# A change to a kernel

A Trainium2 kernel in raw Bass. Each change is traced through the code before it is run; then its result is given, and at the end why.

## The inputs

From the reference program:

~~~python
kernel_name = 'mk_conv_preact_d2_conv_nhwc384_65f3d7'
~~~

The reference program's inputs, by name, type and shape:

~~~text
x: float32 [8, 64, 64, 384]
L0_conv_W_in: float32 [384, 1580]
L0_conv_W_conv: float32 [3, 3, 1, 800]
L0_conv_b_conv: float32 [800]
L0_conv_dt_bias: float32 [12]
L0_conv_A_log: float32 [12]
L0_conv_D_param: float32 [12]
L0_conv_gamma: float32 [768]
L0_conv_beta: float32 [768]
L0_conv_W_out: float32 [768, 384]
~~~

## The kernel

This version passes the check below. Parts that the changes do not touch are left out, as marked.

~~~python
from contextlib import ExitStack
import numpy as np
import concourse.bass as bass
from concourse import mybir
F32 = mybir.dt.float32
F32R = mybir.dt.float32r
ALU = mybir.AluOpType
ACT = mybir.ActivationFunctionType
P = 128
NB, H, W, C = 8, 64, 64, 384
KC = C // P
HEADS, HD, NS = 12, 64, 16
DI = HEADS * HD
ZC = DI // P
XC = ZC + 1
C_AT = 32
ROWS = 8
TT = ROWS * W
TILES = H // ROWS
SUBS = TT // P
NSUB = TILES * SUBS
HG = 4
NG = HEADS // HG
HB = DI // 2
TAPS = 9
# ... lines 26 to 31 stand in the diff
WIN_W, WIN_C = 5, 20
HALF = TT // 2
EPS = 1e-5
LOG_TERMS = 8
NORMS = 2 * KC
SP_STEPS = 12 + LOG_TERMS
GN_STEPS = 10
FIRST_POOL = (2, 3)
FIRST_STEPS = len(FIRST_POOL) * (2 * TAPS - 1)
START = 4
TINY = float(np.finfo(np.float32).tiny)
AHEAD = WIN_C - WIN_C // 2 - 1
# ... lines 44 to 50 stand in the diff
    return v if isinstance(v, int) else e.snap(v)
def walk_scan(e, gb, slot):
    slot(0, 0, 0, first=True)
    with e.Fori(0, TILES // 2 - 1) as pair:
        t0 = e.snap(pair * 2)
        for k in range(1, 2 * SUBS + 1):
            slot(t0 + k // SUBS, (k // SUBS) % 2, k % SUBS)
    for k in range(1, 2 * SUBS):
        t = TILES - 2 + k // SUBS
        slot(t, t % 2, k % SUBS, left=TILES - 1 - t)
# ... lines 61 to 70 left out
def build(nc, A):
    with ExitStack() as ctx:
        def sb(name, *shape, dtype=F32):
            return ctx.enter_context(nc.sbuf_tensor(name, list(shape), dtype))
        def sem(name):
            return ctx.enter_context(nc.semaphore(name))
        w_xbc = sb("w_xbc", P, KC, XC * P)
        w_z = sb("w_z", P, KC, DI)
        w_dt = sb("w_dt", P, KC, HEADS)
# ... lines 80 to 86 stand in the diff
        after = sb("after", P, P)
        ones = sb("ones", P, P)
        ident = sb("ident", P, P)
        to_group = sb("to_group", P, KC, GROUPS)
        from_group = sb("from_group", GROUPS, C)
# ... lines 92 to 98 stand in the diff
        stats = sb("stats", P, KC, 2 * TILES, 6)
        mean_var = sb("mean_var", P, KC, 2)
        g_mean = sb("g_mean", P, KC)
        g_tmp = sb("g_tmp", P, KC)
        g_var = sb("g_var", P, KC)
        g_rstd = sb("g_rstd", P, KC)
        g_red = sb("g_red", GROUPS, 2)
        dt = sb("dt", P, NSUB * HEADS)
        a_dt = sb("a_dt", P, NSUB * HEADS)
        e_from = sb("e_from", P, NSUB * HEADS)
        e_to = sb("e_to", P, NSUB * HEADS)
        e_all = sb("e_all", P, NSUB * HEADS)
        a_hi = sb("a_hi", P, NSUB * HEADS, dtype=F32R)
        a_lo = sb("a_lo", P, NSUB * HEADS)
        cb = sb("cb", P, XC, ROWS + 2, W + 2)
        xs = sb("xs", P, 2, XC, TT)
        ct = sb("ct", NS, 2, TT)
        gate = sb("gate", P, 2, ZC, HALF)
        xres = sb("xres", P, 2, KC, HALF)
        a_tri = sb("a_tri", P, NG, 2, HG * P, dtype=F32R)
# ... lines 119 to 124 stand in the diff
        y = sb("y", P, DI)
        sp0, sp1, sp2 = a_lo, y[:, 0:NSUB * HEADS], y[:, NSUB * HEADS:2 * NSUB * HEADS]
        state = sb("state", NS, DI)
        ln_st = sb("ln_st", P, 2, 6)
        ln_mv = sb("ln_mv", P, 2)
        ln_vm = sb("ln_vm", P, 2)
        ln_rs = sb("ln_rs", P, 2)
        aff = sb("aff", P, ZC, P)
# ... lines 133 to 137 left out
        xs_flat = xs[:].rearrange("p u c n -> p (u c n)")
        def dt_rows(n):
            return xs[0:HEADS, 1, n % 4]
# ... lines 141 to 145 left out
        tr = ctx.enter_context(nc.psum_tensor("tr", [P, 2, 512], F32))
        ring = [ctx.enter_context(nc.psum_tensor(f"ring{i}", [P, 512], F32)) for i in range(2)]
        yp = ctx.enter_context(nc.psum_tensor("yp", [P, 2, 512], F32))
        def l1_num(i):
            return ring[0][:] if i % 2 == 0 else yp[:, 0]
        def l1_den(i):
            return ring[1][:] if i % 2 == 0 else yp[:, 1]
        s_const, s_setup = sem("consts_loaded"), sem("setup_done")
        s_half, s_expa = sem("minus_half_ready"), sem("exp_a_ready")
        s_x = sem("x_loaded")
        s_res = [sem(f"residual_loaded{h}") for h in range(2)]
        s_out = [sem(f"out_stored{i}") for i in range(SUBS)]
        s_xst = sem("x_stats")
        s_gp, s_gv, s_gr = sem("gn_summed"), sem("gn_step"), sem("gn_rstd")
        s_norm, s_zero = sem("x_normalised"), sem("image_zeroed")
        s_dtm, s_dtc = sem("dt_rows_projected"), sem("dt_rows_stored")
        s_dtp, s_sp, s_dte, s_sum, s_exps = (
            sem(n) for n in ("dt_transposed", "softplus_step", "dt_exp", "a_summed", "decays_ready"))
        s_r0p, s_r0 = sem("row0_projected"), sem("row0_stored")
        s_xbc, s_ev = sem("xbc_projected"), sem("xbc_stored")
        s_tap, s_silu = sem("conv_tap"), sem("silu_done")
        s_z, s_zev = sem("z_projected"), sem("z_stored")
# ... lines 168 to 173 stand in the diff
        s_yr, s_yst, s_var, s_rs, s_yn = sem("y_ready"), sem("y_stats"), sem("y_var"), sem("y_rstd"), sem("y_normed")
        s_ynt, s_aff, s_g = sem("y_transposed"), sem("y_scaled"), sem("gated")
        s_lx, s_lc = sem("l1_x_ready"), sem("l1_copy_ready")
        s_lt, s_la, s_lw, s_lb, s_lq = (
            sem(n) for n in ("l1_transposed", "l1_squares", "l1_box_w", "l1_box_read", "l1_box_c"))
        s_ls, s_lr, s_lbase, s_lo = sem("l1_step"), sem("l1_x1_read"), sem("l1_terms"), sem("l1_out")
        s_first = sem("conv_first_tile_step")
        block = ctx.enter_context(nc.Block())
        @block.sync
# ... lines 183 to 189 stand in the diff
                e.dma_start(bufs[name][:], A[name]).then_inc(s_const, 16)
            def load(g, t):
                at = t * TT if isinstance(t, int) else e.snap(t * TT)
                e.dma_start(xb[:, :, bass.ds(at, TT)], A["x"][bass.ds(g, 1)].rearrange("g p k n -> (g p) k n")
                            ).then_inc(s_x, 16)
            def image(gb, more):
                def slot(t, u, i, first=False, left=TILES):
                    g = at_(e, gb + t)
                    if i < 2:
                        e.wait_ge(s_xtr, START + g * SUBS + i + 1)
                        e.dma_start(xres[:, i], A["x"][bass.ds(g, 1), :, :, i * HALF:(i + 1) * HALF]
                                    .rearrange("g p k n -> (g p) k n")).then_inc(s_res[i], 16)
                walk_scan(e, gb, slot)
                with e.Fori(0, TILES) as t:
                    g = at_(e, gb + t)
                    if more:
                        e.wait_ge(s_lx, START + g + 1)
                        e.wait_ge(s_lc, START + g + 1)
                        load(e.snap(g + TILES), t)
                    for i in range(SUBS):
                        e.wait_ge(s_lo, START + g * SUBS + i + 1)
                        e.dma_start(A["out"][bass.ds(g, 1), i * P:(i + 1) * P].rearrange("g p c -> (g p) c"),
# ... lines 212 to 221 left out
        def _(e):
            for counted in (s_xe, s_rs, s_lo):
                e.sem_inc(counted, START)
# ... lines 225 to 229 left out
            def ln_root(sp):
                e.wait_ge(s_var, sp + 1)
                e.wait_ge(s_yn, START + sp)
                e.tensor_tensor(ln_rs[:, 0:1], ln_vm[:, 0:1], minus_half[:, 0:1], ALU.pow).then_inc(s_rs, 1)
                e.wait_ge(s_rs, START + sp * 2 + 1)
                e.tensor_tensor(ln_rs[:, 1:2], ln_vm[:, 1:2], ln_rs[:, 0:1], ALU.mult).then_inc(s_rs, 1)
            e.wait_ge(s_const, 16 * len(CONSTS))
            with e.Fori(0, NB) as b:
# ... lines 238 to 247 left out
                for c in FIRST_POOL:
                    e.wait_ge(s_ev, START + (gb * XC + c + 1) * 2)
                    acc = xs[:, 0, c].rearrange("p (r w) -> p r w", w=W)
                    for tap in range(TAPS):
                        src = cb[:, c, tap // 3:ROWS + tap // 3, tap % 3:tap % 3 + W]
                        weight = w_conv[:, c, tap:tap + 1].unsqueeze(2).to_broadcast([P, ROWS, W])
                        first_step(e.tensor_tensor(product if tap else acc, src, weight, ALU.mult))
                        if tap:
                            first_step(e.tensor_tensor(acc, acc, product, ALU.add))
# ... lines 257 to 259 left out
                def slot(t, u, i, first=False, left=TILES):
                    s = e.snap((gb + t) * SUBS + i)
                    at = e.snap((t * SUBS + i) * HEADS) if not isinstance(t, int) else (t * SUBS + i) * HEADS
                    e.wait_ge(s_d, START + s * NG)
                    for j in range(NG):
                        for part, src in enumerate((a_hi[:].bitcast(F32), a_lo[:])):
                            a = src[:, bass.ds(at + j * HG, HG)]
# ... lines 267 to 280 stand in the diff
                    e.tensor_tensor(sv, sv, e_all[0:NS, bass.ds(at, HEADS)].unsqueeze(2).to_broadcast([NS, HEADS, HD]),
                                    ALU.mult).then_inc(s_ss, 1)
                walk_scan(e, gb, slot)
                ln_root(e.snap((gb + TILES) * SUBS - 1))
                root(e.snap(b * 2 + 1))
                def l1_add(q, g, i):
                    e.wait_ge(s_ls, START + q * 3 + 3)
                    e.wait_ge(s_lr, START + q + 1)
                    e.wait_ge(s_lo, START + q)
                    e.tensor_tensor(total, ratio[:, i % 2], x1_t[:, i % 2], ALU.add).then_inc(s_lbase, 1)
# ... lines 291 to 293 left out
                    e.tensor_tensor(out_b[:, i], total, no_den, ALU.add).then_inc(s_lo, 1)
# ... lines 295 to 299 left out
                end = e.snap(gb + TILES)
# ... lines 301 to 303 left out
        def _(e):
            for counted in (s_d, s_sn, s_y, s_yoff, s_ynt, s_op, s_lq, s_lt):
                e.sem_inc(counted, START)
# ... lines 307 to 318 left out
            def in_proj(gx, tx, c):
                e.wait_ge(s_ev, START + (gx * XC + c) * 2)
# ... lines 321 to 324 left out
            def z_proj(gx, tx, h, q, outs):
                e.wait_ge(s_zev, START + gx * 6 + h * 3 + q)
                e.wait_ge(s_oev, START + outs)
# ... lines 328 to 332 left out
            def out_proj(gx, h, q, gated, zs):
                e.wait_ge(s_g, START + gated)
                e.wait_ge(s_zev, START + zs)
                e.wait_ge(s_oev, START + gx * 4 + h * 2 + q)
# ... lines 337 to 341 left out
            def y_transpose(sp):
                e.wait_ge(s_yn, START + sp + 1)
# ... lines 344 to 346 left out
            e.wait_ge(s_const, 16 * len(CONSTS))
            with e.Fori(0, NB) as b:
# ... lines 349 to 360 left out
                def dt_transpose(n):
                    for i in range(SUBS):
                        at = (n * SUBS + i) * HEADS
# ... lines 364 to 379 left out
                for mask, bank in ((upto, yp[:, 0]), (after, yp[:, 1]), (ones, ring[0][:])):
                    e.matmul(bank[:, 0:NSUB * HEADS], mask[:], a_dt[:], start=True, stop=True).then_inc(s_sum, 1)
# ... lines 382 to 387 left out
                def slot(t, u, i, first=False, left=TILES):
                    g = at_(e, gb + t)
                    s = e.snap(g * SUBS + i)
                    tok = slice(i * P, (i + 1) * P)
                    off, chunks = IN_PROJ[i]
                    chunks = chunks if off <= left else ()
                    e.wait_ge(s_silu, (g + 1) * SPT)
                    e.wait_ge(s_xtr, START + s)
                    if first:
                        e.wait_ge(s_r0, b + 1)
                        e.wait_ge(s_exps, b * 3 + 3)
                    else:
                        e.wait_ge(s_aff, START + s - 1)
                    for c in range(ZC):
                        e.transpose(tr[:, c // KC, (c % KC) * P:(c % KC + 1) * P], xs[:, u, c, tok], ident[:])
                    e.transpose(tr[:, 1, HB:HB + NS], xs[0:NS, u, ZC, tok], ident[0:NS, 0:NS])
                    e.matmul(tr[:, 0, HB:HB + P], xs[0:NS, u, ZC, tok], ct[:, u, tok],
                             start=True, stop=True).then_inc(s_xt, 1)
# ... lines 406 to 409 left out
                    if i == 3 and left:
                        z_proj(e.snap(g + 1), e.snap(t + 1), 0, 0, g * 4 + 2)
                    for j in range(NG):
                        if j == 0:
# ... lines 414 to 419 stand in the diff
                        e.wait_ge(s_at, (s * NG + j) * 2 + 2)
                        for part in range(2):
                            mm = e.matmul(ring[j % 2][:], after_r[:], a_tri[:, j, part], start=(part == 0),
                                          stop=(part == 1))
                        mm.then_inc(s_d, 1)
# ... lines 425 to 441 stand in the diff
                        e.wait_ge(s_zero, b + 1)
                    for n in range(2):
                        e.wait_ge(s_e, s * NG + n + 2)
                        e.matmul(ring[1 - n][:, 0:HB], ct[:, u, tok], state[:, n * HB:(n + 1) * HB],
# ... lines 446 to 448 left out
                    if i == 3 and left:
                        z_proj(e.snap(g + 1), e.snap(t + 1), 0, 1, g * 4 + 2)
                    e.wait_ge(s_xe, START + s + 1)
                    for n in range(2):
                        e.wait_ge(s_t1, s * 2 + n + 1)
                        e.matmul(ring[1 - n][0:NS, 0:HB], b_tok[:, i % 2], x_end[:, n * HB:(n + 1) * HB],
                                 start=True, stop=True).then_inc(s_sn, 1)
                    if i == 1:
                        z_proj(g, t, 1, 2, g * 4)
                    if i == 3 and left:
                        z_proj(e.snap(g + 1), e.snap(t + 1), 0, 2, g * 4 + 2)
                    for q in range(2):
                        if i == 0 and not first:
# ... lines 462 to 465 left out
                end = e.snap(gb + TILES)
# ... lines 467 to 470 left out
                def l1_stage1(q, u, i):
                    e.wait_ge(s_la, START + q * 2)
# ... lines 473 to 475 left out
                def l1_stage2(q, i):
                    e.wait_ge(s_la, START + q * 2 + 2)
                    e.wait_ge(s_lb, START + q * 2)
# ... lines 479 to 483 left out
                def l1_stage3(q, i):
                    e.wait_ge(s_lb, START + q * 2 + 2)
                    e.wait_ge(s_ls, START + q * 3 - 3)
                    for src, bank in ((qw, l1_den(i)), (s2, l1_num(i))):
                        for k in range(KC):
                            mm = e.matmul(bank[:, BAND_LO[k]:BAND_HI[k]], src[:, i % 2, k * P:(k + 1) * P],
                                          band_c[:, k, 0:BAND_HI[k] - BAND_LO[k]], start=(k == 0), stop=(k == KC - 1),
                                          skip_group_check=True)
                    e.wait_ge(s_lr, START + q)
                    for k in range(KC):
                        mm = e.transpose(pb[1][:, k * P:(k + 1) * P], x1c[:, k, i * P:(i + 1) * P], ident[:])
                    mm.then_inc(s_lq, 1)
                def l1_slot(t, u, i, stages=3, last=False):
                    g = at_(e, gb + t)
                    q = e.snap(g * SUBS + i)
                    if i == 0:
                        e.wait_ge(s_lx, START + g + 1)
# ... lines 501 to 503 left out
                    if stages > 2:
                        if i == 2:
                            e.wait_ge(s_lc, START + g + 1)
                        l1_stage3(e.snap(q - 2), (i - 2) % SUBS)
                walk_layer1(e, l1_slot)
                q = e.snap(end * SUBS)
                l1_stage2(e.snap(q - 1), SUBS - 1)
                l1_stage3(e.snap(q - 2), SUBS - 2)
# ... lines 512 to 518 stand in the diff
            def store_xbc(gx, c, halo):
                if halo:
                    e.wait_ge(s_tap, (gx - 1) * TPT + (c // 2 + 1) * TPP)
                    act(cb[:, c, 0:2, :], cb[:, c, ROWS:ROWS + 2, :], ACT.Copy).then_inc(s_ev, 1)
                    e.wait_ge(s_ev, START + (gx * XC + c) * 2 + 1)
                e.wait_ge(s_xbc, gx * XC + c + 1)
                act(cb[:, c, 2:ROWS + 2, 1:W + 1], pb[0][:].rearrange("p (r w) -> p r w", w=W), ACT.Copy
                    ).then_inc(s_ev, 1 if halo else 2)
            def silu(gx, u, c):
                e.wait_ge(s_tap, gx * TPT + (c // 2 + 1) * TPP)
                if c < ZC:
                    act(xs[:, u, c], xs[:, u, c], ACT.Silu, bias=b_conv[:, c:c + 1]).then_inc(s_silu, 1)
                else:
                    act(ct[:, u], xs[C_AT:C_AT + NS, u, c], ACT.Silu, bias=b_conv[C_AT:C_AT + NS, c:c + 1]).then_inc(s_silu, 1)
                    act(xs[0:NS, u, c], xs[0:NS, u, c], ACT.Silu, bias=b_conv[0:NS, c:c + 1]).then_inc(s_silu, 1)
            def silu_z(gx, h, q, free):
# ... lines 535 to 543 stand in the diff
                for c in range(ZC):
                    a = act(aff[:, c], tr[:, c // KC, (c % KC) * P:(c % KC + 1) * P], ACT.Identity,
                            bias=chan[:, 1, c:c + 1], scale=chan[:, 0, c:c + 1])
                a.then_inc(s_aff, 1)
            e.wait_ge(s_const, 16 * len(CONSTS))
            act(neg_a[:], neg_a[:], ACT.Exp).then_inc(s_expa, 1)
            with e.Fori(0, NB) as b:
# ... lines 551 to 553 left out
                act(cb[:, :, 1, 1:W + 1], tr[:, 0, 0:XC * W].rearrange("p (c w) -> p c w", w=W), ACT.Copy).then_inc(s_r0, 1)
# ... lines 555 to 557 left out
                for n in range(TILES):
# ... lines 559 to 561 left out
                    act(dt_rows(n), yp[0:HEADS, n % 2], ACT.Copy).then_inc(s_dtc, 1)
# ... lines 563 to 565 left out
                for n, (dst, src) in enumerate(((e_from, yp[:, 0]), (e_to, yp[:, 1]), (e_all, ring[0][:]))):
                    e.wait_ge(s_sum, b * 3 + n + 1)
                    act(dst[:], src[:, 0:NSUB * HEADS], ACT.Exp).then_inc(s_exps, 1)
# ... lines 569 to 578 left out
                e.wait_ge(s_first, (b + 1) * FIRST_STEPS)
                for c in range(2, XC):
                    silu(gb, 0, c)
                def slot(t, u, i, first=False, left=TILES):
                    g = at_(e, gb + t)
# ... lines 584 to 591 stand in the diff
                        act(mix[:, j], ring[j % 2][:], ACT.Exp).then_inc(s_e, 1)
                        if j == 0 and chunks:
                            store_xbc(e.snap(g + off), chunks[0], True)
                    if not first:
# ... lines 596 to 600 left out
                    if i == 3 and left:
                        silu_z(e.snap(g + 1), 0, 0, g * 4 + 2)
                    if left:
# ... lines 604 to 607 left out
                    for q in range(1, 3):
                        if i == 1:
                            silu_z(g, 1, q, g * 4)
                        if i == 3 and left:
# ... lines 612 to 618 stand in the diff
                    e.wait_ge(s_lt, START + q + 1)
                    act(xg_t[:, i % 2], pb[0][:, 0:C], ACT.Copy).then_inc(s_la, 1)
                    act(sq_t[:, i % 2], pb[0][:, 0:C], ACT.Square).then_inc(s_la, 1)
                def l1_boxes(q, i):
                    e.wait_ge(s_lw, q + 1)
                    act(s2[:, i % 2], tr[:, 0, 0:C], ACT.Square).then_inc(s_lb, 1)
                    act(qw[:, i % 2], tr[:, 1, 0:C], ACT.Copy).then_inc(s_lb, 1)
                def l1_x1(q, i):
                    e.wait_ge(s_lq, START + q + 1)
                    e.wait_ge(s_lo, START + q - 1)
                    act(x1_t[:, i % 2], pb[1][:, 0:C], ACT.Copy).then_inc(s_lr, 1)
                def l1_slot(t, u, i, stages=3, last=False):
# ... lines 631 to 637 left out
                    if i == 1:
                        e.wait_ge(s_lq, START + g * SUBS)
                        at = e.snap(t * TT) if not isinstance(t, int) else t * TT
                        act(x1c, xb[:, :, bass.ds(at, TT)], ACT.Copy).then_inc(s_lc, 1)
                walk_layer1(e, l1_slot)
                l1_boxes(e.snap(end * SUBS - 1), SUBS - 1)
                for i in (SUBS - 2, SUBS - 1):
# ... lines 645 to 651 stand in the diff
                e.memset(g_red[:], 0.0)
                for k in range(KC):
                    e.bn_aggr(mean_var[:, k], stats[:, k, 0:entries].rearrange("p n s -> p (n s)")).then_inc(s_gv, 1)
                e.wait_ge(s_gp, n * 4 + 1)
                e.tensor_scalar(g_red[:, 0:1], yp[0:GROUPS, 0, 0:1], 1.0 / GC, None, ALU.mult).then_inc(s_gv, 1)
                e.wait_ge(s_gp, n * 4 + 2)
                e.tensor_copy(g_mean[:], yp[:, 1, 0:KC]).then_inc(s_gv, 1)
                e.wait_ge(s_gv, at + 5)
                e.tensor_tensor(g_tmp[:], mean_var[:, :, 0], g_mean[:], ALU.subtract).then_inc(s_gv, 1)
                e.wait_ge(s_gv, at + 6)
                e.tensor_tensor(g_tmp[:], g_tmp[:], g_tmp[:], ALU.mult).then_inc(s_gv, 1)
                e.wait_ge(s_gv, at + 7)
                e.tensor_tensor(g_tmp[:], g_tmp[:], mean_var[:, :, 1], ALU.add).then_inc(s_gv, 1)
                e.wait_ge(s_gp, n * 4 + 3)
                e.tensor_scalar(g_red[:, 1:2], yp[0:GROUPS, 0, 1:2], 1.0 / GC, None, ALU.mult).then_inc(s_gv, 1)
                e.wait_ge(s_gp, n * 4 + 4)
                e.tensor_scalar(g_var[:], yp[:, 1, KC:2 * KC], EPS, None, ALU.add).then_inc(s_gv, 1)
            def conv(gx, u, pair, lo, hi):
                at = gx * TPT + pair * TPP
                for n in range(lo, hi):
                    tap, side = n // 2, n % 2
                    if 2 * pair + 1 < XC:
                        c, r0, r1 = 2 * pair + side, 0, ROWS
                    else:
                        c, r0, r1 = 2 * pair, side * ROWS // 2, (side + 1) * ROWS // 2
                    dy, dx = tap // 3, tap % 3
                    src = cb[:, c, r0 + dy:r1 + dy, dx:dx + W]
                    acc = xs[:, u, c, r0 * W:r1 * W].rearrange("p (r w) -> p r w", w=W)
                    if tap == 0:
                        if side == 0 or 2 * pair + 1 < XC:
                            e.wait_ge(s_ev, START + (gx * XC + c + 1) * 2)
                        ins = e.tensor_scalar(acc, src, w_conv[:, c, 0:1], None, ALU.mult)
                    else:
                        e.wait_ge(s_tap, at + n - 1)
# ... lines 686 to 691 stand in the diff
                e.wait_ge(s_zev, START + gx * 6 + h * 3 + 3)
                v = gate[:, h, :, (i % 2) * P:(i % 2 + 1) * P]
                e.tensor_tensor(v, v, aff[:], ALU.mult).then_inc(s_g, 1)
            def add_out(gx, tx, h, q):
# ... lines 696 to 698 left out
                at = tx * TT + h * HALF
                at = e.snap(at) if not isinstance(at, int) else at
                for n, m in enumerate(ms):
                    ins = e.tensor_tensor(xb[:, m, bass.ds(at, HALF)], pb[1][:, n * HALF:(n + 1) * HALF],
                                          xres[:, h, m], ALU.add)
                ins.then_inc(s_oev, 1)
                e.wait_ge(s_oev, START + gx * 4 + h * 2 + q + 1)
                entry = tx * 2 + h
                entry = e.snap(entry) if not isinstance(entry, int) else entry
                for m in ms:
                    e.bn_stats(stats[:, m, bass.ds(entry, 1)].rearrange("p a s -> p (a s)"), xb[:, m, bass.ds(at, HALF)]).then_inc(s_x1st, 1)
# ... lines 710 to 721 stand in the diff
                e.memset(cb[:, :, 0, :], 0.0)
                e.memset(state[:], 0.0).then_inc(s_zero, 1)
                e.wait_ge(s_x, (b + 1) * 16 * TILES)
                for t in range(TILES):
# ... lines 726 to 731 left out
                for lo, hi in ((0, 2 * TT), (2 * TT, H * W)):
                    for k in range(KC):
                        v = xb[:, k, lo:hi]
                        e.tensor_scalar(v, v, g_mean[:, k:k + 1], g_rstd[:, k:k + 1], ALU.subtract, ALU.mult
# ... lines 736 to 738 left out
                conv(gb, 0, 0, 0, TPP)
                at = e.snap(b * SP_STEPS)
                steps = [0]
                def step(ins):
                    steps[0] += 1
                    ins.then_inc(s_sp, 1)
                    e.wait_ge(s_sp, at + steps[0])
                def heads(v):
                    return v[:].unsqueeze(1).to_broadcast([P, NSUB, HEADS])
                def by_head(v):
                    return v[:].rearrange("p (n h) -> p n h", h=HEADS)
# ... lines 750 to 755 left out
                step(e.tensor_scalar(sp2, sp0[:], 2.0, None, ALU.add))
                step(e.reciprocal(sp2, sp2))
                step(e.tensor_tensor(sp0[:], sp0[:], sp2, ALU.mult))
                step(e.tensor_tensor(sp2, sp0[:], sp0[:], ALU.mult))
                step(e.tensor_scalar(dt[:], sp2, 1.0 / (2 * LOG_TERMS + 1), None, ALU.mult))
                for n in range(LOG_TERMS - 1, 0, -1):
                    step(e.scalar_tensor_tensor(out=dt[:], in0=dt[:], scalar=1.0 / (2 * n + 1), in1=sp2,
                                                op0=ALU.add, op1=ALU.mult))
                step(e.scalar_tensor_tensor(out=dt[:], in0=dt[:], scalar=1.0, in1=sp0[:], op0=ALU.add, op1=ALU.mult))
                step(e.scalar_tensor_tensor(out=dt[:], in0=dt[:], scalar=2.0, in1=sp1, op0=ALU.mult, op1=ALU.add))
                step(e.tensor_tensor(by_head(a_dt), by_head(dt), heads(neg_a), ALU.mult))
# ... lines 767 to 769 left out
                for pair in range(1, PAIRS):
                    if 2 * pair in FIRST_POOL:
                        e.wait_ge(s_tap, gb * TPT + pair * TPP)
                        e.sem_inc(s_tap, TPP)
                    else:
                        conv(gb, 0, pair, 0, TPP)
                def slot(t, u, i, first=False, left=TILES):
# ... lines 777 to 798 stand in the diff
                        e.wait_ge(s_e, s * NG + j + 1)
                        v = mix[:, j].rearrange("p (h l) -> p h l", h=HG)
                        e.tensor_tensor(v, v, bc_m[:].unsqueeze(1).to_broadcast([P, HG, P]), ALU.mult).then_inc(s_m, 1)
# ... lines 802 to 808 stand in the diff
                                        ring[1 - n][:, 0:HB].rearrange("p (h d) -> p h d", d=HD),
# ... lines 810 to 841 stand in the diff
                e.wait_ge(s_x1st, end * 2 * KC)
                n1 = e.snap(b * 2 + 1)
                gn_steps(n1, 2 * TILES)
                e.wait_ge(s_gr, n1 + 1)
                def l1_norm(t, u):
                    at = e.snap(t * TT) if not isinstance(t, int) else t * TT
                    for k in range(KC):
                        ins = e.tensor_scalar(xg[u][:, k], xb[:, k, bass.ds(at, TT)], g_mean[:, k:k + 1], g_rstd[:, k:k + 1],
                                              ALU.subtract, ALU.mult)
                    ins.then_inc(s_lx, 1)
                def l1_ratio(q, g, i):
                    e.wait_ge(s_lq, START + q + 1)
                    e.wait_ge(s_lo, START + q - 1)
                    e.tensor_scalar(den[:, i % 2], l1_den(i)[:, 0:C], TINY, None, ALU.max).then_inc(s_ls, 1)
                    e.wait_ge(s_ls, START + q * 3 + 1)
                    e.reciprocal(rec, den[:, i % 2]).then_inc(s_ls, 1)
                    e.wait_ge(s_ls, START + q * 3 + 2)
                    e.tensor_tensor(ratio[:, i % 2], l1_num(i)[:, 0:C], rec, ALU.mult).then_inc(s_ls, 1)
# ... lines 860 to 869 left out
                l1_ratio(e.snap(end * SUBS - 2), last, SUBS - 2)
                l1_ratio(e.snap(end * SUBS - 1), last, SUBS - 1)
def layout(x, w_in, w_conv, b_conv, dt_bias, a_log, d_param, gamma, beta, w_out):
    f = np.float32
    def by_partition(a, k):
        return np.ascontiguousarray(np.moveaxis(a.reshape(k, P, *a.shape[1:]), 0, 1))
    xbc = np.zeros((C, XC * P), f)
    xbc[:, 0:DI + NS] = w_in[:, DI:2 * DI + NS]
    xbc[:, DI + C_AT:DI + C_AT + NS] = w_in[:, 2 * DI + NS:2 * DI + 2 * NS]
    wc, bc = np.zeros((XC * P, TAPS), f), np.zeros((XC * P,), f)
    taps = w_conv.reshape(TAPS, -1).T
# ... lines 881 to 887 stand in the diff
    lo, hi = WIN_W // 2, WIN_W - WIN_W // 2 - 1
    band_w = ((k // W == m // W) & (k >= m - lo) & (k <= m + hi)).astype(f)
    count = band_w.sum(0, keepdims=True)
    lo, hi = WIN_C // 2, WIN_C - WIN_C // 2 - 1
    band = ((ch[:, None] >= ch[None, :] - lo) & (ch[:, None] <= ch[None, :] + hi)).astype(f)
    band_c = np.zeros((P, KC, BANDC), f)
    for n in range(KC):
        band_c[:, n, 0:BAND_HI[n] - BAND_LO[n]] = band[n * P:(n + 1) * P, BAND_LO[n]:BAND_HI[n]]
    xt = x.reshape(NB * TILES, TT, KC, P).transpose(0, 3, 2, 1)
    return {
        "x": np.ascontiguousarray(xt),
        "w_xbc": by_partition(xbc, KC), "w_z": by_partition(w_in[:, 0:DI], KC),
# ... lines 900 to 906 stand in the diff
    }
def kernel(x, L0_conv_W_in, L0_conv_W_conv, L0_conv_b_conv, L0_conv_dt_bias, L0_conv_A_log, L0_conv_D_param,
           L0_conv_gamma, L0_conv_beta, L0_conv_W_out):
    import concourse.bacc as bacc
    from concourse.bass_utils import run_bass_kernel_spmd
    arrays = layout(*(np.asarray(v) for v in (
# ... lines 913 to 920 left out
    return r.results[0]["out"].reshape(NB, H, W, C)
~~~

## The check

Each version is built for the chip and then run in the instruction-level simulator with its race detector on. The run must end, and the outputs must be finite and agree with the reference within bounds. A version can fail by a data race, a semaphore race, a deadlock, NaN or inf, wrong values, a read of memory that it has not written, or a refusal by the build. The simulator fills memory that was never written with NaN and refuses most reads of bytes that still belong to an earlier tile. The race detector takes semaphore waits and drains, with what follows from them, as order. Queue order serves between TensorE's matmuls and transposes, except in the row-tile case below; on another engine it does not order a compute instruction's write after an earlier compute instruction's read, whatever the distance. It also counts as data races, when nothing orders them, two engines on one PSUM bank and 32-partition quadrant, reads included; two matmuls from different row tiles of one tiling mode into one bank and quadrant; and two Pool instructions in which different Q7 cores both read or both write the same 16 partitions, the cores being counted from each operand's start partition. A wait on an engine's compute instruction covers its earlier compute instructions. Most reads of SBUF or PSUM bytes last written under another tensor's name are refused, padding included.

## Change 1, to the kernel above

~~~diff
--- before.py
+++ after.py
@@ -26,6 +26,7 @@
 PAIRS = (XC + 1) // 2
 TPP = 2 * TAPS
 TPT = PAIRS * TPP
+CONV_CUTS = [(2, 8, 8, 10), (2, 8, 12, 14), (2, 8, 8, 10), (2, 8, 12, 14)]
 SPT = XC + 1
 GROUPS = 32
 GC = C // GROUPS
@@ -44,7 +45,7 @@
 BAND_LO = [0, P - AHEAD, 2 * P - AHEAD]
 BAND_HI = [P + WIN_C // 2, 2 * P + WIN_C // 2, C]
 BANDC = max(h - l for l, h in zip(BAND_LO, BAND_HI))
-CONSTS = ["w_xbc", "w_z", "w_dt", "w_out", "w_conv", "b_conv", "chan", "dt_bias", "neg_a", "upto", "after", "ones",
+CONSTS = ["w_xbc", "w_z", "w_dt", "w_out", "w_conv", "b_conv", "chan", "d_heads", "dt_bias", "neg_a", "upto", "after", "ones",
           "ident", "to_group", "from_group", "band_w", "band_wn", "band_c"]
 IN_PROJ = [(1, (2, 3)), (1, (4, 5)), (1, (6,)), (2, (0, 1))]
 def at_(e, v):
@@ -80,7 +81,8 @@
         w_out = sb("w_out", P, ZC, C)
         w_conv = sb("w_conv", P, XC, TAPS)
         b_conv = sb("b_conv", P, XC)
-        chan = sb("chan", P, 3, ZC)
+        chan = sb("chan", P, 2, ZC)
+        d_heads = sb("d_heads", P, HEADS)
         dt_bias = sb("dt_bias", P, HEADS)
         neg_a = sb("neg_a", P, HEADS)
         upto = sb("upto", P, P)
@@ -92,7 +94,6 @@
         band_w = sb("band_w", P, P)
         band_wn = sb("band_wn", P, P)
         band_c = sb("band_c", P, KC, BANDC)
-        diag_d = sb("diag_d", P, ZC, P)
         minus_half = sb("minus_half", P, KC)
         after_r = sb("after_r", P, P, dtype=F32R)
         xb = sb("xb", P, KC, (H + 1) * W)
@@ -119,6 +120,7 @@
         mix = sb("mix", P, NG, HG * P)
         bc_m = sb("bc_m", P, P)
         b_tok = sb("b_tok", P, 2, NS)
+        x_tok = sb("x_tok", P, DI)
         xd = sb("xd", P, 2, DI)
         x_dt, x_end = xd[:, 0], xd[:, 1]
         y_in = sb("y_in", P, DI)
@@ -168,6 +170,7 @@
         s_op, s_oev = sem("out_projected"), sem("out_added")
         s_x1st = sem("x1_stats")
         s_xt, s_xtr = sem("x_transposed"), sem("x_transposed_read")
+        s_xc, s_xdt, s_dx, s_yi = sem("x_copied"), sem("x_dt_ready"), sem("d_x_ready"), sem("y_terms_added")
         s_at, s_d, s_e, s_m = sem("a_tri_ready"), sem("decay_summed"), sem("decay_ready"), sem("mix_ready")
         s_y, s_yoff, s_t1 = sem("y_summed"), sem("y_of_state"), sem("y_of_state_read")
         s_xe, s_sn, s_ss, s_sa = sem("x_end_ready"), sem("state_product"), sem("state_scaled"), sem("state_added")
@@ -183,7 +186,7 @@
         def _(e):
             for counted in (*s_out,):
                 e.sem_inc(counted, START)
-            bufs = dict(w_xbc=w_xbc, w_z=w_z, w_dt=w_dt, w_out=w_out, w_conv=w_conv, b_conv=b_conv, chan=chan,
+            bufs = dict(w_xbc=w_xbc, w_z=w_z, w_dt=w_dt, w_out=w_out, w_conv=w_conv, b_conv=b_conv, chan=chan, d_heads=d_heads,
                         dt_bias=dt_bias, neg_a=neg_a, upto=upto, after=after, ones=ones, ident=ident,
                         to_group=to_group, from_group=from_group, band_w=band_w, band_wn=band_wn, band_c=band_c)
             for name in CONSTS:
@@ -267,14 +270,20 @@
                             e.tensor_tensor(a_tri[:, j, part].rearrange("p (h l) -> p h l", h=HG),
                                             a.unsqueeze(2).to_broadcast([P, HG, P]),
                                             upto[:].unsqueeze(1).to_broadcast([P, HG, P]), ALU.mult).then_inc(s_at, 1)
-                    if not first:
-                        ln_root(e.snap(s - 1))
-                    e.wait_ge(s_xtr, START + s + 1)
+                        if j == 1 and not first:
+                            ln_root(e.snap(s - 1))
+                    def by_head(out, in_, factor):
+                        return e.tensor_tensor(out.rearrange("p (h d) -> p h d", h=HEADS),
+                                               in_.rearrange("p (h d) -> p h d", h=HEADS),
+                                               factor.unsqueeze(2).to_broadcast([P, HEADS, HD]), ALU.mult)
+                    e.wait_ge(s_xc, s + 1)
+                    e.wait_ge(s_y, START + s)
+                    e.wait_ge(s_xe, START + s)
+                    by_head(x_dt, x_tok[:], dt[:, bass.ds(at, HEADS)]).then_inc(s_xdt, 1)
+                    e.wait_ge(s_xdt, s + 1)
                     e.wait_ge(s_sn, START + s * 2)
-                    e.tensor_tensor(x_end[:].rearrange("p (h d) -> p h d", h=HEADS),
-                                    x_dt[:].rearrange("p (h d) -> p h d", h=HEADS),
-                                    e_to[:, bass.ds(at, HEADS)].unsqueeze(2).to_broadcast([P, HEADS, HD]),
-                                    ALU.mult).then_inc(s_xe, 1)
+                    by_head(x_end, x_dt, e_to[:, bass.ds(at, HEADS)]).then_inc(s_xe, 1)
+                    by_head(x_tok[:], x_tok[:], d_heads[:]).then_inc(s_dx, 1)
                     e.wait_ge(s_yoff, START + s * 2 + 2)
                     e.wait_ge(s_sa, START + s * 2)
                     sv = state[:].rearrange("p (h d) -> p h d", h=HEADS)
@@ -414,6 +423,7 @@
                             e.wait_ge(s_sa, START + s * 2)
                         if j == 2:
                             if not first:
+                                e.wait_ge(s_xc, s + 1)
                                 e.wait_ge(s_xtr, START + s + 1)
                                 y_transpose(e.snap(s - 1))
                             e.wait_ge(s_e, s * NG + 1)
@@ -425,17 +435,14 @@
                     if len(chunks) > 1:
                         in_proj(e.snap(g + off), e.snap(t + off), chunks[1])
                     e.wait_ge(s_yr, START + s)
-                    e.wait_ge(s_xtr, START + s + 1)
-                    for c in range(ZC):
-                        e.matmul(yp[:, c // KC, (c % KC) * P:(c % KC + 1) * P], xs[:, u, c, tok], diag_d[:, c],
-                                 start=(c % KC == 0), stop=False, skip_group_check=True)
+                    e.wait_ge(s_xdt, s + 1)
                     for h in range(HEADS):
                         if h % HG == 0:
                             e.wait_ge(s_m, s * NG + h // HG + 1)
                         at = (h % (HEADS // 2)) * HD
                         mm = e.matmul(yp[:, h // (HEADS // 2), at:at + HD],
                                       mix[:, h // HG, (h % HG) * P:(h % HG + 1) * P],
-                                      x_dt[:, h * HD:(h + 1) * HD], start=False,
+                                      x_dt[:, h * HD:(h + 1) * HD], start=(h % (HEADS // 2) == 0),
                                       stop=(h % (HEADS // 2) == HEADS // 2 - 1), skip_group_check=True)
                     mm.then_inc(s_y, 1)
                     if first:
@@ -512,7 +519,7 @@
                 l1_stage3(e.snap(q - 1), SUBS - 1)
         @block.scalar
         def _(e):
-            for counted in (s_lc, s_yn, s_ev, s_zev, s_aff, s_la, s_lb, s_lr):
+            for counted in (s_lc, s_ev, s_zev, s_aff, s_la, s_lb, s_lr):
                 e.sem_inc(counted, START)
             def act(out, in_, func, **kw):
                 return e.activation(out, in_, func, **kw)
@@ -535,9 +542,6 @@
                 e.wait_ge(s_op, START + free)
                 e.wait_ge(s_z, gx * 6 + h * 3 + q + 1)
                 act(gate[:, h, 2 * q:2 * q + 2].rearrange("p c n -> p (c n)"), pb[1][:], ACT.Silu).then_inc(s_zev, 1)
-            def y_norm(sp):
-                e.wait_ge(s_rs, START + sp * 2 + 2)
-                act(y[:], y[:], ACT.Identity, bias=ln_rs[:, 1:2], scale=ln_rs[:, 0:1]).then_inc(s_yn, 1)
             def y_scale(sp):
                 e.wait_ge(s_ynt, START + sp + 1)
                 e.wait_ge(s_g, START + sp)
@@ -584,8 +588,9 @@
                     s = e.snap(g * SUBS + i)
                     off, chunks = IN_PROJ[i]
                     chunks = chunks if off <= left else ()
-                    if not first:
-                        y_norm(e.snap(s - 1))
+                    e.wait_ge(s_xtr, START + s + 1)
+                    e.wait_ge(s_yi, START + s)
+                    act(x_tok[:].rearrange("p (n c) -> p n c", n=2), tr[:, :, 0:HB], ACT.Copy).then_inc(s_xc, 1)
                     e.wait_ge(s_y, START + s)
                     for j in range(NG):
                         e.wait_ge(s_d, START + s * NG + j + 1)
@@ -612,7 +617,6 @@
                             silu_z(e.snap(g + 1), 0, q, g * 4 + 2)
                 walk_scan(e, gb, slot)
                 end = e.snap(gb + TILES)
-                y_norm(e.snap(end * SUBS - 1))
                 y_scale(e.snap(end * SUBS - 1))
                 e.wait_ge(s_gr, b * 2 + 2)
                 def l1_squares(q, i):
@@ -645,7 +649,7 @@
                     l1_x1(e.snap((end - 1) * SUBS + i), i)
         @block.vector
         def _(e):
-            for counted in (s_lx, s_ls, s_sa, s_xtr, s_oev, s_g, s_yr):
+            for counted in (s_lx, s_ls, s_sa, s_xtr, s_oev, s_g, s_yr, s_yi, s_yn):
                 e.sem_inc(counted, START)
             def gn_steps(n, entries):
                 at = n * GN_STEPS
@@ -686,6 +690,9 @@
                         ins = e.scalar_tensor_tensor(out=acc, in0=src, scalar=w_conv[:, c, tap:tap + 1], in1=acc,
                                                      op0=ALU.mult, op1=ALU.add)
                     ins.then_inc(s_tap, 1)
+            def y_norm(sp):
+                e.wait_ge(s_rs, START + sp * 2 + 2)
+                e.tensor_scalar(y[:], y[:], ln_rs[:, 0:1], ln_rs[:, 1:2], ALU.mult, ALU.add).then_inc(s_yn, 1)
             def gate_rows(sp, gx, i):
                 h = i // 2
                 e.wait_ge(s_aff, START + sp + 1)
@@ -710,12 +717,10 @@
             e.memset(cb[:], 0.0)
             e.memset(xb[:, :, H * W:(H + 1) * W], 0.0).then_inc(s_setup, 1)
             e.wait_ge(s_const, 16 * len(CONSTS))
-            for c in range(ZC):
-                e.tensor_scalar(diag_d[:, c], ident[:], chan[:, 2, c:c + 1], None, ALU.mult).then_inc(s_setup, 1)
             e.wait_ge(s_expa, 1)
             e.tensor_copy(after_r[:], after[:]).then_inc(s_setup, 1)
             e.tensor_scalar(neg_a[:], neg_a[:], -1.0, None, ALU.mult).then_inc(s_setup, 1)
-            e.wait_ge(s_setup, ZC + 3)
+            e.wait_ge(s_setup, 3)
             with e.Fori(0, NB) as b:
                 gb = e.snap(b * TILES)
                 e.wait_ge(s_yoff, START + gb * SUBS * 2)
@@ -777,22 +782,19 @@
                     g = at_(e, gb + t)
                     s = e.snap(g * SUBS + i)
                     at = e.snap((t * SUBS + i) * HEADS) if not isinstance(t, int) else (t * SUBS + i) * HEADS
+                    cuts = CONV_CUTS[i]
                     e.wait_ge(s_xt, s + 1)
-                    e.wait_ge(s_y, START + s)
-                    e.wait_ge(s_xe, START + s)
-                    dtv = dt[:, bass.ds(at, HEADS)]
-                    for n in range(2):
-                        e.tensor_tensor(x_dt[:, n * HB:(n + 1) * HB].rearrange("p (h d) -> p h d", d=HD),
-                                        tr[:, n, 0:HB].rearrange("p (h d) -> p h d", d=HD),
-                                        dtv[:, n * HEADS // 2:(n + 1) * HEADS // 2].unsqueeze(2).to_broadcast([P, HEADS // 2, HD]),
-                                        ALU.mult)
                     e.tensor_copy(b_tok[:, i % 2], tr[:, 1, HB:HB + NS])
                     e.tensor_tensor(bc_m[:], tr[:, 0, HB:HB + P], upto[:], ALU.mult).then_inc(s_xtr, 1)
                     if left:
                         if i == 0:
                             e.wait_ge(s_y, START + g * SUBS)
                         g1 = e.snap(g + 1)
-                        conv(g1, 1 - u, i, 0, 12)
+                        conv(g1, 1 - u, i, 0, cuts[0])
+                    if not first:
+                        y_norm(e.snap(s - 1))
+                    if left:
+                        conv(g1, 1 - u, i, cuts[0], cuts[1])
                     for j in range(NG):
                         if j == 0:
                             e.wait_ge(s_xtr, START + s + 1)
@@ -802,7 +804,7 @@
                     if not first:
                         gate_rows(e.snap(s - 1), g if i else e.snap(g - 1), (i - 1) % SUBS)
                     if left:
-                        conv(g1, 1 - u, i, 12, TPP)
+                        conv(g1, 1 - u, i, cuts[1], cuts[2])
                     for n in range(2):
                         e.wait_ge(s_yoff, START + s * 2 + n + 1)
                         e.tensor_tensor(y_in[:, n * HB:(n + 1) * HB].rearrange("p (h d) -> p h d", d=HD),
@@ -810,32 +812,40 @@
                                         e_from[:, bass.ds(at + n * HEADS // 2, HEADS // 2)].unsqueeze(2)
                                         .to_broadcast([P, HEADS // 2, HD]), ALU.mult).then_inc(s_t1, 1)
                     e.wait_ge(s_t1, s * 2 + 2)
+                    e.wait_ge(s_dx, s + 1)
+                    e.tensor_tensor(y_in[:], y_in[:], x_tok[:], ALU.add).then_inc(s_yi, 1)
+                    e.wait_ge(s_yi, START + s + 1)
                     e.wait_ge(s_ynt, START + s)
                     e.tensor_tensor(y[:].rearrange("p (n c) -> p n c", n=2), yp[:, :, 0:HB],
                                     y_in[:].rearrange("p (n c) -> p n c", n=2), ALU.add).then_inc(s_yr, 1)
                     e.wait_ge(s_yr, START + s + 1)
                     for n in range(2):
                         e.bn_stats(ln_st[:, n], y[:, n * HB:(n + 1) * HB]).then_inc(s_yst, 1)
+                    e.wait_ge(s_yst, s * 3 + 2)
+                    e.memset(g_red[:], 0.0)
+                    e.bn_aggr(ln_mv[:], ln_st[:].rearrange("p n s -> p (n s)")).then_inc(s_yst, 1)
+                    if left:
+                        conv(g1, 1 - u, i, cuts[2], cuts[3])
+                    e.wait_ge(s_yst, s * 3 + 3)
+                    e.wait_ge(s_rs, START + s * 2)
+                    e.tensor_scalar(ln_vm[:, 1:2], ln_mv[:, 0:1], -1.0, None, ALU.mult)
+                    e.tensor_scalar(ln_vm[:, 0:1], ln_mv[:, 1:2], EPS, None, ALU.add).then_inc(s_var, 1)
+                    if left:
+                        conv(g1, 1 - u, i, cuts[3], TPP)
+                    e.wait_ge(s_ss, s + 1)
+                    for n in range(2):
+                        e.wait_ge(s_sn, START + s * 2 + n + 1)
+                        v = state[:, n * HB:(n + 1) * HB]
+                        e.tensor_tensor(v, ring[1 - n][0:NS, 0:HB], v, ALU.add).then_inc(s_sa, 1)
                     for q in range(2):
                         if i == 0 and not first:
                             add_out(e.snap(g - 1), t - 1, 1, q)
                         if i == 2:
                             add_out(g, t, 0, q)
-                    e.wait_ge(s_yst, s * 3 + 2)
-                    e.wait_ge(s_ss, s + 1)
-                    for n in range(2):
-                        e.wait_ge(s_sn, START + s * 2 + n + 1)
-                        v = state[:, n * HB:(n + 1) * HB]
-                        e.tensor_tensor(v, ring[1 - n][0:NS, 0:HB], v, ALU.add).then_inc(s_sa, 1)
-                        if n == 0:
-                            e.bn_aggr(ln_mv[:], ln_st[:].rearrange("p n s -> p (n s)")).then_inc(s_yst, 1)
-                    e.wait_ge(s_yst, s * 3 + 3)
-                    e.wait_ge(s_rs, START + s * 2)
-                    e.tensor_scalar(ln_vm[:, 1:2], ln_mv[:, 0:1], -1.0, None, ALU.mult)
-                    e.tensor_scalar(ln_vm[:, 0:1], ln_mv[:, 1:2], EPS, None, ALU.add).then_inc(s_var, 1)
                 walk_scan(e, gb, slot)
                 end = e.snap(gb + TILES)
                 last = e.snap(end - 1)
+                y_norm(e.snap(end * SUBS - 1))
                 gate_rows(e.snap(end * SUBS - 1), last, SUBS - 1)
                 for q in range(2):
                     add_out(last, TILES - 1, 1, q)
@@ -881,7 +891,7 @@
     wc[0:DI + NS], bc[0:DI + NS] = taps[0:DI + NS], b_conv[0:DI + NS]
     at = DI + C_AT
     wc[at:at + NS], bc[at:at + NS] = taps[DI + NS:], b_conv[DI + NS:]
-    chan = np.stack([gamma.reshape(ZC, P), beta.reshape(ZC, P), np.repeat(d_param, HD).reshape(ZC, P)])
+    chan = np.stack([gamma.reshape(ZC, P), beta.reshape(ZC, P)])
     k, m = np.arange(P)[:, None], np.arange(P)[None, :]
     ch, grp = np.arange(C), np.arange(GROUPS)
     to_group = (ch[:, None] // GC == grp[None, :]).astype(f)
@@ -900,7 +910,7 @@
         "w_dt": by_partition(w_in[:, 2 * DI + 2 * NS:], KC), "w_out": by_partition(w_out, ZC),
         "w_conv": by_partition(wc, XC), "b_conv": by_partition(bc, XC),
         "chan": np.ascontiguousarray(chan.transpose(2, 0, 1)),
-        "dt_bias": np.tile(dt_bias, (P, 1)), "neg_a": np.tile(a_log, (P, 1)),
+        "d_heads": np.tile(d_param, (P, 1)), "dt_bias": np.tile(dt_bias, (P, 1)), "neg_a": np.tile(a_log, (P, 1)),
         "upto": (k <= m).astype(f), "after": (k > m).astype(f), "ones": np.ones((P, P), f),
         "ident": np.eye(P, dtype=f), "to_group": by_partition(to_group, KC),
         "from_group": np.ascontiguousarray(to_group.T), "band_w": band_w, "band_wn": band_w * count, "band_c": band_c,
~~~

### Trace

1. Hunks in order.
 - Constants: `CONV_CUTS`; `"d_heads"` joins `CONSTS`.
 - SBUF: `chan` shrinks to 2 rows, `d_heads` and `x_tok` are added, `diag_d` goes.
 - Semaphores: `s_xc`, `s_xdt`, `s_dx`, `s_yi`.
 - Pool: `ln_root(s-1)` moves after `a_tri` j=1; Pool makes `x_dt`, `x_end` and D·x in `x_tok`.
 - TensorE: `y_transpose` gets a wait on `s_xc`; the diagonal matmuls go; `start` moves to h=0 and h=6.
 - ScalarE: `y_norm` leaves; a copy `tr` → `x_tok` comes.
 - VectorE: START for `s_yi` and `s_yn`, `y_norm`, setup count 3, conv in five pieces, `y_in += x_tok`, a `g_red` memset, and `state` adds before `add_out`.
 - Host: `chan` and `d_heads`.

2. Constants and setup. `d_heads` is [128, 12], tiled on the host, in `bufs`, loaded under its own name. Pool waits `16 * len(CONSTS)`, which grows with the list. `s_setup` increments left: the memset of `xb`, `after_r`, `neg_a`; that is 3, matching `wait_ge(s_setup, 3)`. Whether an unprinted line waits on `s_setup` cannot be seen. SBUF: `diag_d` frees 3072 B, `x_tok` takes 3072 B, `chan` loses 24 and `d_heads` adds 48: growth 24 B before padding.

3. `x_tok` filling. ScalarE runs `wait_ge(s_xtr, START + s + 1)`, then copies `tr[:, :, 0:HB]`, 2×384 columns. VectorE had waited `s_xt` s+1 and put `s_xtr` on its last read of `tr`, so the transposes are done and VectorE has left both banks. All six chunks fill columns 0..383 of both banks. No VectorE/ScalarE bank overlap.

4. Can TensorE write `tr` under this copy? In slot s, `y_transpose` follows `s_xc` s+1. The next slot's transposes wait only `s_xtr` and `s_aff` START+s'-1. For s=0, s'=1 the `s_aff` threshold is START+0, already met, and the first slot has no `y_transpose`. But TensorE in slot 0 ran `wait_ge(s_xdt, s + 1)` before the y matmuls, and Pool's `x_dt` waited `s_xc` 1. So the copy precedes. In later slots `s_xdt` gives the same order.

5. Reuse of `x_tok`. Pool reads it (x_dt, `s_xdt`), waits `s_xdt` s+1, then rewrites it in place (`s_dx`). VectorE waits `s_dx` s+1 and adds (`s_yi`). The next ScalarE copy waits `s_yi` START+s. Values: s=0 needs START; s=1 needs START+1, raised by slot 0; the last, s=255, needs START+255. Every pair of uses is joined by a wait.

6. `x_dt` and `x_end`. Pool waits `s_y` START+s (TensorE finished reading the old `x_dt`) and `s_xe` START+s (its own old read). `x_end` waits `s_xdt` and `s_sn` START+2s. Operands are SBUF only, as the Trainium skill's PSUM page requires of GpSimd, and all start at partition 0, so each core keeps its own partitions.

7. y in PSUM. For bank 0: h=0 has `start=True` and clears the bank's bits, then h=1..5 write disjoint columns with bits clear and overwrite. The same holds for h=6..11 in bank 1. The Trainium skill's PSUM rules give exactly this for one first matmul per bank with disjoint columns. The D term now comes from `x_tok` times `d_heads` by head, the same product as `np.repeat(d_param, HD)`. `wait_ge(s_yr, START + s)` protects the previous read of `yp`.

8. Removed `s_xtr` wait before the diagonal: what else did it cover? `b_tok` is read by the state product, which waits `s_t1` from a later VectorE instruction; covered. `xs` is now read by TensorE only in the transposes, before the `s_y` that conv waits for at i=0.

9. `y_norm` on VectorE. It waits `s_rs` START+2sp+2, so `ln_rs` is complete. Its write of `y` follows the `bn_stats` reads, waited through `s_yst`. Pool's next `ln_rs` write waits `s_yn` START+sp. The next y add waits `s_ynt` START+s, behind the transpose. The softplus alias of `y` comes after `gate_rows` has waited `s_aff`, behind that transpose too.
 Did ScalarE's old `y_norm` order something else? It stood after `y_scale(s-1)`, so at the batch end the last `y_transpose` was behind that `tr` read. Now VectorE's `gate_rows` waits `s_aff` for it before the final `y_norm`, so `s_yn` still carries it. ScalarE's slot start now waits `s_xtr` of slot s, which is behind all of VectorE slot s-1.

10. LayerNorm scratch. `ln_st` is rewritten after `s_yst` 3s+3. `ln_mv` is rewritten in slot s+1 after `y_norm(s)` waited `s_rs`, which followed `s_var`. `ln_vm` waits `s_rs` START+2s. `y_in` is updated after `s_t1` 2s+2, read after `s_yi` START+s+1, and rewritten after `s_yr`.

11. `memset(g_red)` in the slot. The last TensorE reads of `g_red` precede `s_gp` n*4+4, waited in `gn_steps`. The next group-norm memset follows waits on `s_yst` that cover this one. It is harmless.

12. Conv cuts. (2, 8, 8, 10): 0-2, 2-8, empty, 8-10, 10-18. (2, 8, 12, 14): 0-2, 2-8, 8-12, 12-14, 14-18. All 18 steps occur once, in order; each waits `at + n - 1`, so the accumulator written two steps before is done. `g1` is set under the same `left`.

13. Is there a cycle? Middle slot s:
 - VectorE raises `s_xtr` and does conv 0-2, waiting `s_ev` from an earlier slot. `y_norm(s-1)` waits `ln_root(s-1)`, which needs `s_var` of slot s-1 and `a_tri` j=0,1, allowed by `s_d` of slot s-1.
 - ScalarE copies, TensorE j=0 and j=1 go; j=2 waits `s_xc`, `s_yn` and the first exp, all reachable. VectorE then takes the mix steps.
 - Pool's `x_dt` follows `s_xc`; TensorE finishes y and yoff; VectorE reaches `s_yi` with `s_dx`.
 
14. Late conv: does ScalarE's silu, waiting for the pair, starve something VectorE needs? The exact place of silu is in left-out lines. `s_z` q=1,2 silus print after that block, and the q=2 `z_proj` stands after the state products. VectorE's conv end needs y, yoff, `s_dx`, `s_ynt` and `s_rs`, not the state products. The state adds come after conv, and TensorE's products precede its `out_proj`, so moving `add_out` after the adds fits TensorE's order. TensorE j=0 of the next slot waits `s_sa`, reachable. No cycle in the printed lines.

15. `xres` after the move: the load of `xres[:, 1]` waits `s_xtr` of slot i=1, behind `add_out` in slot i=0. It stays ordered.

16. Weighing. No fault survives. The riskiest new access is ScalarE's read of `tr` against TensorE's transposes of the second slot; `wait_ge(s_xdt, s + 1)`, behind Pool's `s_xc` wait, closes it. The residue is left-out lines, mainly the silu position and `s_setup` waits. A pass is forecast.

Verdict before the run: it passes the check (chance of passing: 86 in 100).

### Result

The version passed the check.

## Why change 1 passed

A near version failed with a data race:

~~~text
PsumBankConflict: PSUM bank conflict (core 0): Activation READ(tr) and the earlier DVE READ(tr) both use PSUM bank 2, partitions 0-31, and nothing orders them: the earlier instruction is DVE instruction #123 and engine Activation is only synchronized with DVE instructions through #121.
Prior Instruction I-7027 : DVE TensorTensor out=[dt.float32@bc_m_set:[[128, 128], [1, 128]]] in=[dt.float32@tr_set+384:[[1024, 128], [1, 128]], dt.float32@upto_set:[[128, 128], [1, 128]]] op=AluOpType.mult  update:S[x_transposed_read]++1
[cut]
~~~

From that version to this one (the hunks that bear on the fault; 12 others are left out):

~~~diff
--- before.py
+++ after.py
@@ -592,9 +589,7 @@
                     off, chunks = IN_PROJ[i]
                     chunks = chunks if off <= left else ()
-                    e.wait_ge(s_xt, s + 1)
+                    e.wait_ge(s_xtr, START + s + 1)
                     e.wait_ge(s_yi, START + s)
                     act(x_tok[:].rearrange("p (n c) -> p n c", n=2), tr[:, :, 0:HB], ACT.Copy).then_inc(s_xc, 1)
-                    if not first:
-                        y_norm(e.snap(s - 1))
                     e.wait_ge(s_y, START + s)
                     for j in range(NG):
~~~

The riskiest place is ScalarE's new copy of `tr[:, :, 0:HB]` into `x_tok`. VectorE reads the same two banks of `tr` in that slot: `b_tok` from `tr[:, 1, HB:HB + NS]` and `bc_m` from `tr[:, 0, HB:HB + P]`.

The near version let ScalarE start on `e.wait_ge(s_xt, s + 1)`, which says only that TensorE has written `tr`. VectorE starts on the same wait, so both engines could read one bank together. The message names this pair: an Activation READ of `tr` and the DVE TensorTensor that writes `bc_m` and updates `x_transposed_read`, both on bank 2, partitions 0-31.

This version waits `e.wait_ge(s_xtr, START + s + 1)`. `s_xtr` is raised by the `bc_m` instruction, VectorE's last read of `tr` in the slot, and a wait on it covers the earlier `b_tok` read, so ScalarE enters after VectorE has left.

The columns are disjoint, which does not help. The deciding rule is in the check's text and the skill's PSUM page: two engines on one bank and quadrant conflict, reads included. The page reports this measured on trn2, ScalarE read with VectorE read among the cases. The printed hunk also takes `y_norm` out of ScalarE's slot, which the message does not name; the other 12 hunks are not printed.

The trace in hindsight. Step 3 decided it: it named the `s_xtr` wait and the absence of a VectorE/ScalarE overlap. Step 16 ranked a different access, TensorE's later transposes, as riskiest; the near run points to step 3's.

Step 8 is false where it says "`xs` is now read by TensorE only in the transposes": in the same slot, `e.matmul(tr[:, 0, HB:HB + P], xs[0:NS, u, ZC, tok], ct[:, u, tok]` reads it too. That matmul carries `s_xt`, so the conclusion holds.

Step 14 rested on left-out lines for silu's position, and step 2 for other `s_setup` waits; the pass settles both for the simulator. The counts of steps 5 and 12 are correct: last slot 255, all 18 conv steps. Step 12 is false where it says each step waits `at + n - 1`: the two steps of tap 0 do not, and they read no accumulator. Step 4 is false where it says the next slot's transposes wait only `s_xtr` and `s_aff`: they also wait `s_silu`, and the conclusion, which rests on `s_xdt`, is not affected.

To carry over. When a second engine starts reading a PSUM bank that another engine already reads, check that it waits for that engine's last read of the bank, and not only for the TensorE write, even if the columns are disjoint.
